# A change to a kernel

A Trainium2 kernel in Tile for eight cores. Each change is traced through the code before it is run; then its result is given, and at the end why.

## The inputs

From the reference program:

~~~python
kernel_name = 'mk_adj_resnorm_d2_adj_128_f2acd6'
~~~

The reference program's inputs, by name, type and shape, before any split over the cores:

~~~text
x: bfloat16 [16, 1024, 128]
adj: bfloat16 [1024, 1024]
L0_gnn_others_weight: bfloat16 [128, 128]
L0_gnn_self_weight: bfloat16 [128, 128]
L0_gnn_att_weight: bfloat16 [256, 1]
L1_gnn_w3_w: bfloat16 [128, 256]
L1_gnn_w3_b: bfloat16 [128]
L1_gnn_u3_w: bfloat16 [128, 128]
L1_gnn_u3_b: bfloat16 [128]
L1_gnn_w4_w: bfloat16 [128, 256]
L1_gnn_w4_b: bfloat16 [128]
L1_gnn_w5_w: bfloat16 [128, 256]
L1_gnn_w5_b: bfloat16 [128]
L1_gnn_u5_w: bfloat16 [128, 128]
L1_gnn_u5_b: bfloat16 [128]
~~~

## The kernel

This version passes the check below. Lines that stand in the diff are not repeated here, as marked.

~~~python
import concourse.bass as bass
import concourse.tile as tile
from concourse import mybir
from concourse.masks import make_identity
from concourse.libnrt import ArmIdentity
from concourse.kernels.custom_comms.operand import get_peer_info
BF = mybir.dt.bfloat16
HF = mybir.dt.float16
F32 = mybir.dt.float32
ALU = mybir.AluOpType
ACT = mybir.ActivationFunctionType
AX = mybir.AxisListType
B, N, D, T = 2, 1024, 128, 8
STEPS = 5
CLAMP = 60.0
PHYS = {a.logical: a.pa for a in (ArmIdentity(k, n=128) for k in range(128))}
def input_shard_spec():
    return {"x": (("core_a", "core_b", "hbm"), None, None)}
def kernel(tc, ins, outs):
    nc = tc.nc
    out = outs[0]
    with (
        tc.sbuf_pool(name="const", bufs=1) as cp,
        tc.sbuf_pool(name="work", bufs=2) as wp,
        tc.psum_pool(name="ps", bufs=8) as pp,
    ):
        def bank(dt=F32):
            return pp.tile([128, 512 if dt == F32 else 1024], dt, tag="ps", name="ps")
        xn = []
        for b in range(B):
            t = cp.tile([128, T, D], BF, name=f"xn{b}")
            nc.sync.dma_start(out=t[:].rearrange("p (h t) d -> p h (t d)", h=2),
                              in_=ins["x"][b].rearrange("(h p t) d -> p h (t d)", h=2, t=4))
            xn.append(t)
        wo = cp.tile([128, 128], BF, name="wo")
        nc.scalar.dma_start(out=wo[:], in_=ins["L0_gnn_others_weight"][:, :])
        att = cp.tile([128, 2], BF, name="att")
        nc.scalar.dma_start(out=att[:], in_=ins["L0_gnn_att_weight"][:, :].rearrange("(c f) o -> f (c o)", c=2))
        wself = cp.tile([128, 128], BF, name="wself")
        nc.scalar.dma_start(out=wself[:], in_=ins["L0_gnn_self_weight"][:, :])
        adj = cp.tile([128, T, N], BF, name="adj")
        adj_v = ins["adj"][:, :].rearrange("(h p t) m -> p h t m", h=2, t=4)
# ... lines 43 to 293 stand in the diff
        out_v = out[:, :, :].rearrange("(r b) (h p t) d -> b p r h (t d)", b=B, t=4, h=2)
        land = [adj[:].rearrange("p r (h f) -> p h r f", h=2), maskT[:].rearrange("p r (h f) -> p h r f", h=2)]
        land = [adj[:].rearrange("p r f -> p (r f)").rearrange("p (h r f) -> p h r f", h=2, r=8),
                maskT[:].rearrange("p r f -> p (r f)").rearrange("p (h r f) -> p h r f", h=2, r=8)]
        def send(cc, b, hh, o):
            recv = cc.sems[b * 2 + hh]
            for arm in tc.SwitchCoreId([mybir.EngineType.Pool, mybir.EngineType.SP], n=128):
                me = arm.logical % 8
                peers = [PHYS[arm.logical - me + r] for r in range(8)]
                if me != 0:
                    info = get_peer_info(peers[me], peers[0])
                    cc.remote_dma(land[b][:, hh, me, :], o, remote_sem=recv, pid=info.peer_pid, routing_id=info.peer_routing_id,
                                  dma_engine_mask=info.peer_dma_mask)
                else:
                    total = sum(bin(get_peer_info(peers[r], peers[0]).peer_dma_mask).count("1") for r in range(1, 8))
                    cc.wait_entry_barrier(synchronizes=[land[b][:, hh, 1:8, :]])
# ... lines 310 to 340 stand in the diff
~~~

## The check

Each version is built for the chip and then run in the instruction-level simulator with its race detector on. The run must end, and the outputs must be finite and agree with the reference within bounds. A version can fail by a data race, a semaphore race, a deadlock, NaN or inf, wrong values, a read of memory that it has not written, or a refusal by the build. The simulator fills memory that was never written with NaN and refuses most reads of bytes that still belong to an earlier tile. Tile gives a tile its slot at its first write; tiles of one tag take their slots in the order in which the code first writes them, while other ready work may be reordered; a deadlock over slots is found when the kernel is built. The race detector takes semaphore waits and drains, with what follows from them, as order. Queue order serves between TensorE's matmuls and transposes, except in the row-tile case below; on another engine it does not order a compute instruction's write after an earlier compute instruction's read, whatever the distance. It also counts as data races, when nothing orders them, two engines on one PSUM bank and 32-partition quadrant, reads included; two matmuls from different row tiles of one tiling mode into one bank and quadrant; and two Pool instructions in which different Q7 cores both read or both write the same 16 partitions, the cores being counted from each operand's start partition. A wait on an engine's compute instruction covers its earlier compute instructions. Most reads of SBUF or PSUM bytes last written under another tensor's name are refused, padding included.

## Change 1, to the kernel above

~~~diff
--- before.py
+++ after.py
@@ -43,251 +43,316 @@
         for t in range(T):
             nc.sync.dma_start(out=adj[:, t, :], in_=adj_v[:, t // 4, t % 4, :])
         wl = cp.tile([128, 3, 256], BF, name="wl")
+        ul = cp.tile([128, 2, 128], BF, name="ul")
+        bl = cp.tile([128, 5], BF, name="bl")
         for i, k in enumerate(("w3", "w4", "w5")):
-            nc.gpsimd.dma_start(out=wl[:, i, :], in_=ins[f"L1_gnn_{k}_w"][:, :])
-        ul = cp.tile([128, 2, 128], BF, name="ul")
+            nc.sync.dma_start(out=wl[:, i, :], in_=ins[f"L1_gnn_{k}_w"][:, :])
         for i, k in enumerate(("u3", "u5")):
-            nc.gpsimd.dma_start(out=ul[:, i, :], in_=ins[f"L1_gnn_{k}_w"][:, :])
-        bl = cp.tile([128, 5], BF, name="bl")
+            nc.sync.dma_start(out=ul[:, i, :], in_=ins[f"L1_gnn_{k}_w"][:, :])
         for i, k in enumerate(("w3", "w4", "w5", "u3", "u5")):
-            nc.gpsimd.dma_start(out=bl[:, i:i + 1], in_=ins[f"L1_gnn_{k}_b"][:].rearrange("(p o) -> p o", o=1))
+            nc.sync.dma_start(out=bl[:, i:i + 1], in_=ins[f"L1_gnn_{k}_b"][:].rearrange("(p o) -> p o", o=1))
         ident = cp.tile([128, 128], BF, name="ident")
-        make_identity(nc, ident[:])
         identh = cp.tile([128, 128], HF, name="identh")
-        nc.gpsimd.tensor_copy(identh[:], ident[:])
         identf = cp.tile([128, 128], F32, name="identf")
-        nc.gpsimd.tensor_copy(identf[:], ident[:])
         ones4 = cp.tile([4, 128], F32, name="ones4")
-        nc.gpsimd.memset(ones4[:], 1.0)
         ones1 = cp.tile([128, 1], BF, name="ones1")
-        nc.gpsimd.memset(ones1[:], 1.0)
         coef = cp.tile([4, 4], F32, name="coef")
-        nc.gpsimd.memset(coef[:], 0.0)
-        for c0, k0, v in ((0, 0, 0.5), (0, 2, -0.5), (2, 0, 1.0), (2, 2, 1.0)):
-            nc.gpsimd.affine_select(out=coef[:, c0:c0 + 2], in_=coef[:, c0:c0 + 2], compare_op=ALU.not_equal, fill=v,
-                                    base=-k0, pattern=[[-1, 2]], channel_multiplier=1)
-        eps = cp.tile([128, 1], F32, name="eps")
-        nc.gpsimd.memset(eps[:], 1e-5)
-        nc.scalar.preload_act_table_set("natural_log_exp_and_others")
+        def constants():
+            make_identity(nc, ident[:])
+            nc.gpsimd.tensor_copy(identf[:], ident[:])
+            nc.gpsimd.memset(ones4[:], 1.0)
+            nc.gpsimd.memset(ones1[:], 1.0)
+            nc.gpsimd.memset(coef[:], 0.0)
+            for c0, k0, v in ((0, 0, 0.5), (0, 2, -0.5), (2, 0, 1.0), (2, 2, 1.0)):
+                nc.gpsimd.affine_select(out=coef[:, c0:c0 + 2], in_=coef[:, c0:c0 + 2], compare_op=ALU.not_equal, fill=v,
+                                        base=-k0, pattern=[[-1, 2]], channel_multiplier=1)
+            nc.gpsimd.tensor_copy(identh[:], ident[:])
         def transposes(srcs, dt=BF):
             ps = bank(dt)
             idt = {BF: ident, HF: identh}[dt]
             for i, s in enumerate(srcs):
                 nc.tensor.transpose(ps[:, i * 128:(i + 1) * 128], s, idt[:])
             return ps
-        ps = transposes([wo[:]])
-        woT = cp.tile([128, 128], BF, name="woT")
-        nc.vector.tensor_copy(woT[:], ps[:, 0:128])
-        ps = bank()
-        nc.tensor.matmul(ps[:, 0:2], lhsT=woT[:], rhs=att[:], start=True, stop=True)
-        wv = cp.tile([128, 3], F32, name="wv")
-        nc.vector.tensor_copy(wv[:, 0:2], ps[:, 0:2])
-        nc.vector.tensor_tensor(wv[:, 2:3], wv[:, 0:1], wv[:, 1:2], ALU.add)
-        whi = cp.tile([128, 3], BF, name="whi")
-        nc.vector.tensor_copy(whi[:], wv[:])
-        wlo = cp.tile([128, 3], F32, name="wlo")
-        nc.vector.tensor_tensor(wlo[:], wv[:], whi[:], ALU.subtract)
-        wr = cp.tile([128, 2, 2, 2], BF, name="wr")
-        for part, src in ((0, whi), (1, wlo)):
-            nc.vector.tensor_copy(wr[:, :, 0, part], src[:, 2:3].to_broadcast([128, 2]))
-            nc.vector.tensor_copy(wr[:, :, 1, part], src[:, 0:2])
-        xT, hf, xr = [], [], []
-        psS = bank()
-        for b in range(B):
-            ps = transposes([xn[b][:, t, :] for t in range(T)])
-            t = cp.tile([128, N], BF, name=f"xT{b}")
-            nc.vector.tensor_copy(t[:], ps[:])
-            xT.append(t)
-            xk = cp.tile([128, 2, 4, 2, 64], BF, name=f"xk{b}")
-            for hp in range(2):
-                nc.scalar.copy(xk[:, hp], ps[:].rearrange("d (h t pp hp) -> d hp t h pp", h=2, t=4, hp=2)[:, hp])
-            for k in range(8):
-                o = (b * 8 + k) * 4
-                nc.tensor.matmul(psS[:, o:o + 4], lhsT=xk[:, k // 4, k % 4].rearrange("d h p -> d (h p)"), rhs=wr[:, k % 2].rearrange("d a c -> d (a c)"), start=True, stop=True)
-        red = cp.tile([128, B, 4, 2, 2], F32, name="red")
-        nc.vector.tensor_reduce(red[:].rearrange("p b t e k -> p (b t e k)"), psS[:, 0:64].rearrange("p (c two) -> p c two", two=2), AX.X, ALU.add)
-        raw = cp.tile([128, B, 3, 4], F32, name="raw")
-        for e in range(2):
-            nc.vector.tensor_copy(raw[:, :, e, :], red[:, :, :, e, 0])
-        nc.vector.tensor_tensor(raw[:, :, 2, :], red[:, :, :, 0, 1], red[:, :, :, 1, 1], ALU.add)
-        sc = cp.tile([128, B, 12], F32, name="sc")
-        rawf = raw[:].rearrange("p b k t -> p b (k t)")
-        nc.vector.scalar_tensor_tensor(sc[:], rawf, 0.1, rawf, ALU.mult, ALU.max)
-        st4 = cp.tile([128, 4], F32, name="st4")
-        nc.vector.tensor_reduce(st4[:, 0:2], sc[:], AX.X, ALU.max)
-        nc.vector.tensor_reduce(st4[:, 2:4], sc[:], AX.X, ALU.min, negate=True)
-        ps = bank()
-        nc.tensor.transpose(ps[0:4, 0:128], st4[:], identf[:])
-        r4 = cp.tile([4, 1], F32, name="r4")
-        nc.vector.tensor_reduce(r4[:], ps[0:4, 0:128], AX.X, ALU.max)
-        c4 = cp.tile([4, 4], F32, name="c4")
-        nc.vector.tensor_scalar(c4[:], coef[:], r4[:], None, ALU.mult)
-        ps = bank()
-        nc.tensor.matmul(ps[:, 0:4], lhsT=ones4[:], rhs=c4[:], start=True, stop=True)
-        CR = cp.tile([128, 4], F32, name="CR")
-        nc.vector.tensor_copy(CR[:], ps[:, 0:4])
-        ex = cp.tile([128, B, 12], F32, name="ex")
-        for b in range(B):
-            nc.vector.tensor_scalar(ex[:, b], sc[:, b], CR[:, b:b + 1], CLAMP, ALU.subtract, ALU.min)
-        nc.vector.tensor_scalar(ex[:], ex[:], -CLAMP, None, ALU.max)
-        exb = cp.tile([128, B, 3, 4], BF, name="exb")
-        nc.scalar.activation(exb[:].rearrange("p b k t -> p b (k t)"), ex[:], ACT.Exp)
-        eo = cp.tile([128, B, 3, 4], F32, name="eo")
-        nc.vector.tensor_copy(eo[:], exb[:])
-        for b in range(B):
-            h = cp.tile([128, T, 128], F32, name=f"hf{b}")
-            x2 = cp.tile([128, T, 128], F32, name=f"xr{b}")
-            for hh in range(2):
-                ps = bank()
-                for i in range(4):
-                    s = hh * 4 + i
-                    nc.tensor.matmul(ps[:, i * 128:(i + 1) * 128], lhsT=xT[b][:, s * 128:(s + 1) * 128], rhs=wo[:], start=True, stop=True)
-                nc.scalar.copy(h[:, hh * 4:hh * 4 + 4, :].rearrange("p t d -> p (t d)"), ps[:])
-            for hh in range(2):
-                ps = bank()
-                for i in range(4):
-                    s = hh * 4 + i
-                    nc.tensor.matmul(ps[:, i * 128:(i + 1) * 128], lhsT=xT[b][:, s * 128:(s + 1) * 128], rhs=wself[:], start=True, stop=True)
-                f = slice(hh * 4, hh * 4 + 4)
-                nc.vector.tensor_tensor(x2[:, f, :].rearrange("p t d -> p (t d)"), ps[:], xn[b][:, f, :].rearrange("p t d -> p (t d)"), ALU.add)
-            hf.append(h)
-            xr.append(x2)
+        hf = [cp.tile([128, T, 128], F32, name=f"hf{b}") for b in range(B)]
+        xr = [cp.tile([128, T, 128], F32, name=f"xr{b}") for b in range(B)]
+        xT = [cp.tile([128, N], BF, name=f"xT{b}") for b in range(B)]
         adjT = cp.tile([128, T, N], BF, name="adjT")
         maskT = cp.tile([128, T, N], BF, name="maskT")
-        psZ = bank()
-        for t in range(T):
-            av = adj[:, t, :].rearrange("p (h q s) -> p h s q", h=2, s=4)
-            ps = transposes([av[:, s // 4, s % 4, :] for s in range(T)])
-            dst = adjT[:, :, t * 128:(t + 1) * 128]
-            nc.scalar.copy(dst, ps[:].rearrange("q (s p) -> q s p", s=T))
-            nc.vector.tensor_scalar(maskT[:, :, t * 128:(t + 1) * 128], dst, 0.0, None, ALU.is_gt)
-            mn = wp.tile([128, N], BF, name="mn", bufs=3)
-            nc.vector.tensor_scalar(mn[:], adj[:, t, :], 0.0, None, ALU.is_gt)
-            mv = mn[:].rearrange("p (h q s) -> p h s q", h=2, s=4)
-            for s in range(T):
-                o = psZ[:, s * 3:s * 3 + 2] if t < 4 else psZ[:, s * 3 + 2:s * 3 + 3]
-                r = exb[:, :, s // 4, t] if t < 4 else ones1[:]
-                nc.tensor.matmul(o, lhsT=mv[:, s // 4, s % 4, :], rhs=r, start=(t == 0 and s == 0), stop=(t == T - 1 and s == T - 1), skip_group_check=True)
-        zz = cp.tile([128, T, 3], F32, name="zz")
-        nc.vector.tensor_copy(zz[:].rearrange("p s c -> p (s c)"), psZ[:, 0:24])
+        mn = cp.tile([128, T, N], BF, name="mn")
+        exb = cp.tile([128, B, 3, 4], BF, name="exb")
+        eo = cp.tile([128, B, 3, 4], F32, name="eo")
         rz = cp.tile([128, B, 2, T], F32, name="rz")
-        cg = cp.tile([128, B, T], F32, name="cg")
-        for b in range(B):
-            gb = eo[:, b, 2, :].unsqueeze(1).to_broadcast([128, 2, 4])
-            c8 = cg[:, b].rearrange("p (h s) -> p h s", h=2)
-            nc.vector.tensor_tensor(c8, zz[:, :, 2].rearrange("p (h s) -> p h s", h=2), gb, ALU.mult)
-            nc.vector.tensor_tensor(cg[:, b], cg[:, b], zz[:, :, b], ALU.add)
-        nc.vector.tensor_scalar(cg[:], cg[:], 1e-30, None, ALU.max)
-        nc.vector.reciprocal(rz[:, :, 0, :], cg[:])
-        for b in range(B):
-            gb = eo[:, b, 2, :].unsqueeze(1).to_broadcast([128, 2, 4])
-            nc.vector.tensor_tensor(rz[:, b, 1].rearrange("p (h s) -> p h s", h=2), rz[:, b, 0].rearrange("p (h s) -> p h s", h=2), gb, ALU.mult)
-        wsum = cp.tile([128, 3, 128], F32, name="wsum")
-        nc.vector.tensor_tensor(wsum[:], wl[:, :, 0:128], wl[:, :, 128:256], ALU.add)
-        wbf = cp.tile([128, 5, 128], HF, name="wbf")
-        nc.vector.tensor_copy(wbf[:, 0, :], wsum[:, 1, :])
-        nc.vector.tensor_tensor(wbf[:, 1, :], wsum[:, 0, :], wsum[:, 1, :], ALU.subtract)
-        nc.vector.tensor_copy(wbf[:, 2, :], wsum[:, 2, :])
-        nc.vector.tensor_copy(wbf[:, 3:5, :], ul[:])
-        ps = transposes([wbf[:, i, :] for i in range(5)], HF)
         wT = cp.tile([128, 5, 128], HF, name="wT")
-        nc.vector.tensor_copy(wT[:].rearrange("p a b -> p (a b)"), ps[:, 0:640])
         W4, D34, W5, U3, U5 = (wT[:, i, :] for i in range(5))
         bias = cp.tile([128, 3], F32, name="bias")
-        nc.vector.tensor_tensor(bias[:, 0:2], bl[:, 0:2], bl[:, 3:4].to_broadcast([128, 2]), ALU.add)
-        nc.vector.tensor_tensor(bias[:, 2:3], bl[:, 2:3], bl[:, 4:5], ALU.add)
-        def layernorm(y, dst, T=T):
-            st = wp.tile([128, T, 6], F32, name="st")
-            mv = wp.tile([128, T, 2], F32, name="mv")
-            rs = wp.tile([128, T], F32, name="rs")
-            nm = wp.tile([128, T], F32, name="nm")
-            for t in range(T):
-                nc.vector.bn_stats(st[:, t, :], y[:, t, :])
-                nc.vector.bn_aggr(mv[:, t, :], st[:, t, :])
-            lv = wp.tile([128, T], F32, name="lv")
-            nc.scalar.activation(lv[:], mv[:, :, 1], ACT.Ln, bias=eps[:])
-            nc.scalar.activation(rs[:], lv[:], ACT.Exp, scale=-0.5)
-            nc.vector.scalar_tensor_tensor(nm[:], mv[:, :, 0], -1.0, rs[:], ALU.mult, ALU.mult)
-            for t in range(T):
-                if t % 2 == 0:
-                    nc.vector.tensor_scalar(dst[:, t, :], y[:, t, :], mv[:, t, 0:1], rs[:, t:t + 1], ALU.subtract, ALU.mult)
+        hp = [cp.tile([128, 2, T, 128], BF, name=f"hp{b}") for b in range(B)]
+        h0 = [cp.tile([128, T, 128], HF, name=f"h0{b}") for b in range(B)]
+        hT, hN = [None] * B, [None] * B
+        def moments(y, mv, ts):
+            for i, t in enumerate(ts):
+                st = wp.tile([128, 6], F32, name="st", bufs=8)
+                nc.vector.bn_stats(st[:], y(t))
+                nc.vector.bn_aggr(mv[:, i, :], st[:])
+        def rstd(mv):
+            n = mv.shape[1]
+            rs = wp.tile([128, 2, n], F32, name=f"rs{n}", bufs=4)
+            nc.gpsimd.tensor_scalar(rs[:, 0, :], mv[:, :, 1], 1e-5, -0.5, ALU.add, ALU.pow)
+            nc.gpsimd.tensor_tensor(rs[:, 1, :], mv[:, :, 0], rs[:, 0, :], ALU.mult)
+            nc.gpsimd.tensor_scalar(rs[:, 1, :], rs[:, 1, :], -1.0, None, ALU.mult)
+            return rs
+        def normalize(dst, src, rs, i, on_act):
+            if on_act:
+                nc.scalar.activation(dst, src, ACT.Identity, bias=rs[:, 1, i:i + 1], scale=rs[:, 0, i:i + 1])
+            else:
+                nc.vector.tensor_scalar(dst, src, rs[:, 0, i:i + 1], rs[:, 1, i:i + 1], ALU.mult, ALU.add)
+        E = mybir.EngineType
+        with tc.manual_schedule(engines={E.PE, E.DVE, E.Activation, E.Pool}):
+            nc.scalar.preload_act_table_set("exp_and_others")
+            constants()
+            psw = transposes([wo[:]])
+            woT = cp.tile([128, 128], BF, name="woT")
+            nc.vector.tensor_copy(woT[:], psw[:, 0:128])
+            psx = [transposes([xn[0][:, t, :] for t in range(T)])]
+            psa = bank()
+            nc.tensor.matmul(psa[:, 0:2], lhsT=woT[:], rhs=att[:], start=True, stop=True)
+            wv = cp.tile([128, 3], F32, name="wv")
+            nc.vector.tensor_copy(wv[:, 0:2], psa[:, 0:2])
+            nc.vector.tensor_tensor(wv[:, 2:3], wv[:, 0:1], wv[:, 1:2], ALU.add)
+            whi = cp.tile([128, 3], BF, name="whi")
+            nc.vector.tensor_copy(whi[:], wv[:])
+            wlo = cp.tile([128, 3], F32, name="wlo")
+            nc.vector.tensor_tensor(wlo[:], wv[:], whi[:], ALU.subtract)
+            wr = cp.tile([128, 2, 2, 2], BF, name="wr")
+            for part, src in ((0, whi), (1, wlo)):
+                nc.vector.tensor_copy(wr[:, :, 0, part], src[:, 2:3].to_broadcast([128, 2]))
+                nc.vector.tensor_copy(wr[:, :, 1, part], src[:, 0:2])
+            psx.append(transposes([xn[1][:, t, :] for t in range(T)]))
+            psS = bank()
+            for b in range(B):
+                xk = cp.tile([128, 2, 4, 2, 64], BF, name=f"xk{b}")
+                for half in range(2):
+                    nc.scalar.copy(xk[:, half], psx[b][:].rearrange("d (h t pp hp) -> d hp t h pp", h=2, t=4, hp=2)[:, half])
+                nc.vector.tensor_copy(xT[b][:], psx[b][:])
+                for k in range(8):
+                    o = (b * 8 + k) * 4
+                    nc.tensor.matmul(psS[:, o:o + 4], lhsT=xk[:, k // 4, k % 4].rearrange("d h p -> d (h p)"), rhs=wr[:, k % 2].rearrange("d a c -> d (a c)"),
+                                     start=True, stop=True)
+            def proj(b, w):
+                for hh in range(2):
+                    ps = bank()
+                    for i in range(4):
+                        s = hh * 4 + i
+                        nc.tensor.matmul(ps[:, i * 128:(i + 1) * 128], lhsT=xT[b][:, s * 128:(s + 1) * 128], rhs=w[:], start=True, stop=True)
+                    f = slice(hh * 4, hh * 4 + 4)
+                    if w is wo:
+                        nc.scalar.copy(hf[b][:, f, :].rearrange("p t d -> p (t d)"), ps[:])
+                    else:
+                        nc.vector.tensor_tensor(xr[b][:, f, :].rearrange("p t d -> p (t d)"), ps[:], xn[b][:, f, :].rearrange("p t d -> p (t d)"), ALU.add)
+            def natural_mask(t):
+                nc.vector.tensor_scalar(mn[:, t, :], adj[:, t, :], 0.0, None, ALU.is_gt)
+            def flip_adj(t, on_act=True):
+                av = adj[:, t, :].rearrange("p (h q s) -> p h s q", h=2, s=4)
+                ps = transposes([av[:, s // 4, s % 4, :] for s in range(T)])
+                dst = adjT[:, :, t * 128:(t + 1) * 128]
+                src = ps[:].rearrange("q (s p) -> q s p", s=T)
+                if on_act:
+                    nc.scalar.copy(dst, src)
                 else:
-                    nc.scalar.activation(dst[:, t, :], y[:, t, :], ACT.Identity, bias=nm[:, t:t + 1], scale=rs[:, t:t + 1])
-        hT, hN, h0 = [None] * B, [None] * B, [None] * B
-        def l0_out(b):
-            hp = cp.tile([128, 2, T, 128], BF, name=f"hp{b}")
+                    nc.vector.tensor_copy(dst, src)
+            def flip_mask(t):
+                nc.vector.tensor_scalar(maskT[:, :, t * 128:(t + 1) * 128], adjT[:, :, t * 128:(t + 1) * 128], 0.0, None, ALU.is_gt)
+            red = cp.tile([128, B, 4, 2, 2], F32, name="red")
+            nc.vector.tensor_reduce(red[:].rearrange("p b t e k -> p (b t e k)"), psS[:, 0:64].rearrange("p (c two) -> p c two", two=2), AX.X, ALU.add)
+            raw = cp.tile([128, B, 3, 4], F32, name="raw")
+            for e in range(2):
+                nc.vector.tensor_copy(raw[:, :, e, :], red[:, :, :, e, 0])
+            nc.vector.tensor_tensor(raw[:, :, 2, :], red[:, :, :, 0, 1], red[:, :, :, 1, 1], ALU.add)
+            sc = cp.tile([128, B, 12], F32, name="sc")
+            rawf = raw[:].rearrange("p b k t -> p b (k t)")
+            nc.vector.scalar_tensor_tensor(sc[:], rawf, 0.1, rawf, ALU.mult, ALU.max)
+            st4 = cp.tile([128, 4], F32, name="st4")
+            nc.vector.tensor_reduce(st4[:, 0:2], sc[:], AX.X, ALU.max)
+            nc.vector.tensor_reduce(st4[:, 2:4], sc[:], AX.X, ALU.min, negate=True)
+            ps4 = bank()
+            nc.tensor.transpose(ps4[0:4, 0:128], st4[:], identf[:])
+            natural_mask(0)
+            r4 = cp.tile([4, 1], F32, name="r4")
+            nc.vector.tensor_reduce(r4[:], ps4[0:4, 0:128], AX.X, ALU.max)
+            c4 = cp.tile([4, 4], F32, name="c4")
+            nc.vector.tensor_scalar(c4[:], coef[:], r4[:], None, ALU.mult)
+            psc = bank()
+            nc.tensor.matmul(psc[:, 0:4], lhsT=ones4[:], rhs=c4[:], start=True, stop=True)
+            natural_mask(1)
+            CR = cp.tile([128, 4], F32, name="CR")
+            nc.vector.tensor_copy(CR[:], psc[:, 0:4])
+            ex = cp.tile([128, B, 12], F32, name="ex")
+            for b in range(B):
+                nc.vector.tensor_scalar(ex[:, b], sc[:, b], CR[:, b:b + 1], CLAMP, ALU.subtract, ALU.min)
+            nc.vector.tensor_scalar(ex[:], ex[:], -CLAMP, None, ALU.max)
+            nc.scalar.activation(exb[:].rearrange("p b k t -> p b (k t)"), ex[:], ACT.Exp)
+            flip_adj(0)
+            proj(0, wo)
+            proj(1, wo)
+            proj(0, wself)
+            natural_mask(2)
+            proj(1, wself)
+            nc.vector.tensor_copy(eo[:], exb[:])
+            nc.scalar.preload_act_table_set("sigmoid_and_others")
+            psZ = bank()
+            def denom(t):
+                mv = mn[:, t, :].rearrange("p (h q s) -> p h s q", h=2, s=4)
+                for s in range(T):
+                    o = psZ[:, s * 3:s * 3 + 2] if t < 4 else psZ[:, s * 3 + 2:s * 3 + 3]
+                    r = exb[:, :, s // 4, t] if t < 4 else ones1[:]
+                    nc.tensor.matmul(o, lhsT=mv[:, s // 4, s % 4, :], rhs=r, start=(t == 0 and s == 0), stop=(t == T - 1 and s == T - 1), skip_group_check=True)
+            flip_adj(1)
+            denom(0)
+            flip_mask(0)
+            natural_mask(3)
+            denom(1)
+            flip_adj(2)
+            flip_mask(1)
+            natural_mask(4)
+            denom(2)
+            denom(3)
+            flip_adj(3)
+            flip_mask(2)
+            natural_mask(5)
+            denom(4)
+            flip_adj(4)
+            flip_mask(3)
+            natural_mask(6)
+            denom(5)
+            flip_adj(5)
+            denom(6)
+            natural_mask(7)
+            denom(7)
+            zz = cp.tile([128, T, 3], F32, name="zz")
+            nc.vector.tensor_copy(zz[:].rearrange("p s c -> p (s c)"), psZ[:, 0:24])
+            cg = cp.tile([128, B, T], F32, name="cg")
+            for b in range(B):
+                gb = eo[:, b, 2, :].unsqueeze(1).to_broadcast([128, 2, 4])
+                c8 = cg[:, b].rearrange("p (h s) -> p h s", h=2)
+                nc.vector.tensor_tensor(c8, zz[:, :, 2].rearrange("p (h s) -> p h s", h=2), gb, ALU.mult)
+                nc.vector.tensor_tensor(cg[:, b], cg[:, b], zz[:, :, b], ALU.add)
+            nc.vector.tensor_scalar(cg[:], cg[:], 1e-27, None, ALU.max)
+            nc.vector.reciprocal(rz[:, :, 0, :], cg[:])
+            for b in range(B):
+                gb = eo[:, b, 2, :].unsqueeze(1).to_broadcast([128, 2, 4])
+                nc.vector.tensor_tensor(rz[:, b, 1].rearrange("p (h s) -> p h s", h=2), rz[:, b, 0].rearrange("p (h s) -> p h s", h=2), gb, ALU.mult)
+            def scaled(b, k, hh, eng):
+                f = slice(hh * 4, hh * 4 + 4)
+                eng.tensor_tensor(hp[b][:, k, f, :], hf[b][:, f, :], rz[:, b, k, f].unsqueeze(2).to_broadcast([128, 4, 128]), ALU.mult)
+            def l0_mm(b):
+                pt = [bank(), bank()]
+                for e in range(2):
+                    for t in range(4):
+                        for s in range(4):
+                            nc.tensor.matmul(pt[e][:, t * 128:(t + 1) * 128], lhsT=maskT[:, e * 4 + s, t * 128:(t + 1) * 128], rhs=hp[b][:, 0, e * 4 + s, :],
+                                             start=(s == 0), stop=(s == 3))
+                pb = bank()
+                for t in range(4):
+                    for s in range(T):
+                        nc.tensor.matmul(pb[:, t * 128:(t + 1) * 128], lhsT=maskT[:, s, 512 + t * 128:512 + (t + 1) * 128], rhs=hp[b][:, 1, s, :],
+                                         start=(s == 0), stop=(s == T - 1))
+                return pt, pb
+            scaled(0, 0, 0, nc.vector)
             for hh in range(2):
-                f = slice(hh * 4, hh * 4 + 4)
-                nc.vector.tensor_tensor(hp[:, 0, f, :], hf[b][:, f, :], rz[:, b, 0, f].unsqueeze(2).to_broadcast([128, 4, 128]), ALU.mult)
-                nc.gpsimd.tensor_tensor(hp[:, 1, f, :], hf[b][:, f, :], rz[:, b, 1, f].unsqueeze(2).to_broadcast([128, 4, 128]), ALU.mult)
-            y = wp.tile([128, T, 128], F32, name="y")
-            pt = [bank(), bank()]
-            for e in range(2):
+                scaled(0, 1, hh, nc.gpsimd)
+            scaled(0, 0, 1, nc.vector)
+            flip_adj(6)
+            flip_adj(7)
+            for t in range(4, T):
+                flip_mask(t)
+            for hh in range(2):
+                scaled(1, 0, hh, nc.vector)
+            for hh in range(2):
+                scaled(1, 1, hh, nc.gpsimd)
+            pA = l0_mm(0)
+            wbf = cp.tile([128, 5, 128], HF, name="wbf")
+            wsum = cp.tile([128, 3, 128], F32, name="wsum")
+            def l1_weights():
+                nc.gpsimd.tensor_tensor(wsum[:], wl[:, :, 0:128], wl[:, :, 128:256], ALU.add)
+                nc.gpsimd.tensor_copy(wbf[:, 0, :], wsum[:, 1, :])
+                nc.gpsimd.tensor_tensor(wbf[:, 1, :], wsum[:, 0, :], wsum[:, 1, :], ALU.subtract)
+                nc.gpsimd.tensor_copy(wbf[:, 2, :], wsum[:, 2, :])
+                nc.gpsimd.tensor_copy(wbf[:, 3:5, :], ul[:])
+                nc.gpsimd.tensor_tensor(bias[:, 0:2], bl[:, 0:2], bl[:, 3:4].to_broadcast([128, 2]), ALU.add)
+                nc.gpsimd.tensor_tensor(bias[:, 2:3], bl[:, 2:3], bl[:, 4:5], ALU.add)
+            def l0_y(b, pt, pb):
+                y = wp.tile([128, T, 128], F32, name="y")
+                mv = [wp.tile([128, 4, 2], F32, name="mv", bufs=8) for _ in range(2)]
                 for t in range(4):
-                    for s in range(4):
-                        nc.tensor.matmul(pt[e][:, t * 128:(t + 1) * 128], lhsT=maskT[:, e * 4 + s, t * 128:(t + 1) * 128], rhs=hp[:, 0, e * 4 + s, :],
-                                         start=(s == 0), stop=(s == 3))
-            for e in range(2):
+                    nc.vector.scalar_tensor_tensor(y[:, t, :], pt[0][:, t * 128:(t + 1) * 128], eo[:, b, 0, t:t + 1], xr[b][:, t, :], ALU.mult, ALU.add)
                 for t in range(4):
-                    nc.vector.scalar_tensor_tensor(y[:, t, :], pt[e][:, t * 128:(t + 1) * 128], eo[:, b, e, t:t + 1], (xr[b] if e == 0 else y)[:, t, :], ALU.mult, ALU.add)
-            pb = bank()
-            for t in range(4):
-                for s in range(T):
-                    nc.tensor.matmul(pb[:, t * 128:(t + 1) * 128], lhsT=maskT[:, s, 512 + t * 128:512 + (t + 1) * 128], rhs=hp[:, 1, s, :],
-                                     start=(s == 0), stop=(s == T - 1))
-            nc.vector.tensor_tensor(y[:, 4:8, :].rearrange("p t d -> p (t d)"), pb[:], xr[b][:, 4:8, :].rearrange("p t d -> p (t d)"), ALU.add)
-            h = cp.tile([128, T, 128], HF, name=f"h0{b}")
-            layernorm(y, h)
-            h0[b] = h
-            hN[b] = h
-            ps = transposes([h[:, t, :] for t in range(T)], HF)
+                    nc.vector.scalar_tensor_tensor(y[:, t, :], pt[1][:, t * 128:(t + 1) * 128], eo[:, b, 1, t:t + 1], y[:, t, :], ALU.mult, ALU.add)
+                    if t:
+                        moments(lambda k: y[:, k, :], mv[0][:, t - 1:t], [t - 1])
+                moments(lambda k: y[:, k, :], mv[0][:, 3:4], [3])
+                rs = [rstd(mv[0])]
+                nc.vector.tensor_tensor(y[:, 4:8, :].rearrange("p t d -> p (t d)"), pb[:], xr[b][:, 4:8, :].rearrange("p t d -> p (t d)"), ALU.add)
+                for t in range(4):
+                    normalize(h0[b][:, t, :], y[:, t, :], rs[0], t, True)
+                moments(lambda k: y[:, k, :], mv[1], range(4, 8))
+                rs.append(rstd(mv[1]))
+                for t in range(4):
+                    normalize(h0[b][:, 4 + t, :], y[:, 4 + t, :], rs[1], t, t % 2 == 0)
+                hN[b] = h0[b]
+            pB = l0_mm(1)
+            l0_y(0, *pA)
+            l1_weights()
+            psw = transposes([wbf[:, i, :] for i in range(5)], HF)
+            nc.scalar.copy(wT[:].rearrange("p a b -> p (a b)"), psw[:, 0:640])
+            l0_y(1, *pB)
+        def flip_in(b):
+            ps = transposes([h0[b][:, t, :] for t in range(T)], HF)
             ht = wp.tile([128, N], HF, name=f"hT{b}")
             nc.scalar.copy(ht[:], ps[:])
             hT[b] = ht
-        def agg(b):
-            mT = wp.tile([128, N], BF, name=f"mT{b}")
-            for hh in range(2):
-                c = slice(hh * 512, (hh + 1) * 512)
+        CS = [slice(0, 512), slice(512, 1024)]
+        class Gate:
+            def __init__(self, b):
+                self.b, self.h = b, hT[b]
+                self.new = wp.tile([128, N], HF, name=f"hT{b}")
+                self.mT = wp.tile([128, N], BF, name=f"mT{b}")
+                self.pr, self.ph, self.rh, self.z = [None] * 2, [None] * 2, [None] * 2, [None] * 2
+            def agg(self, hh):
                 pm = bank()
                 for s in range(T):
-                    nc.tensor.matmul(pm[:], lhsT=hN[b][:, s, :], rhs=adjT[:, s, c], start=(s == 0), stop=(s == T - 1))
-                nc.vector.tensor_copy(mT[:, c], pm[:])
-            return mT
-        def gates(b, mT):
-            h = hT[b]
-            new = wp.tile([128, N], HF, name=f"hT{b}")
-            cs = [slice(hh * 512, (hh + 1) * 512) for hh in range(2)]
-            pr, ph, rh, z = [None] * 2, [None] * 2, [None] * 2, [None] * 2
-            for hh, c in enumerate(cs):
-                pr[hh] = bank()
-                nc.tensor.matmul(pr[hh][:], lhsT=U3, rhs=h[:, c], start=True, stop=False)
-                nc.tensor.matmul(pr[hh][:], lhsT=W4, rhs=mT[:, c], start=False, stop=True)
+                    nc.tensor.matmul(pm[:], lhsT=hN[self.b][:, s, :], rhs=adjT[:, s, CS[hh]], start=(s == 0), stop=(s == T - 1))
+                nc.vector.tensor_copy(self.mT[:, CS[hh]], pm[:])
+            def reset(self, hh):
+                c, h = CS[hh], self.h
+                self.pr[hh] = bank()
+                nc.tensor.matmul(self.pr[hh][:], lhsT=U3, rhs=h[:, c], start=True, stop=False)
+                nc.tensor.matmul(self.pr[hh][:], lhsT=W4, rhs=self.mT[:, c], start=False, stop=True)
                 r = wp.tile([128, 512], HF, name="r", bufs=4)
-                nc.scalar.activation(r[:], pr[hh][:], ACT.Sigmoid, bias=bias[:, 1:2])
-                rh[hh] = wp.tile([128, 512], HF, name="rh", bufs=4)
-                nc.vector.tensor_tensor(rh[hh][:], r[:], h[:, c], ALU.mult)
-            for hh, c in enumerate(cs):
-                ph[hh] = bank()
-                nc.tensor.matmul(ph[hh][:], lhsT=W5, rhs=mT[:, c], start=True, stop=False)
-            for hh, c in enumerate(cs):
-                nc.tensor.matmul(pr[hh][:], lhsT=D34, rhs=mT[:, c], start=False, stop=True, skip_group_check=True)
-                z[hh] = wp.tile([128, 512], HF, name="z", bufs=4)
-                nc.scalar.activation(z[hh][:], pr[hh][:], ACT.Sigmoid, bias=bias[:, 0:1])
-            for hh, c in enumerate(cs):
-                nc.tensor.matmul(ph[hh][:], lhsT=U5, rhs=rh[hh][:], start=False, stop=True)
+                nc.scalar.activation(r[:], self.pr[hh][:], ACT.Sigmoid, bias=bias[:, 1:2])
+                self.rh[hh] = wp.tile([128, 512], HF, name="rh", bufs=4)
+                nc.vector.tensor_tensor(self.rh[hh][:], r[:], h[:, c], ALU.mult)
+            def cand(self, hh):
+                self.ph[hh] = bank()
+                nc.tensor.matmul(self.ph[hh][:], lhsT=W5, rhs=self.mT[:, CS[hh]], start=True, stop=False)
+            def update(self, hh):
+                nc.tensor.matmul(self.pr[hh][:], lhsT=D34, rhs=self.mT[:, CS[hh]], start=False, stop=True, skip_group_check=True)
+                self.z[hh] = wp.tile([128, 512], HF, name="z", bufs=4)
+                nc.scalar.activation(self.z[hh][:], self.pr[hh][:], ACT.Sigmoid, bias=bias[:, 0:1])
+            def mix(self, hh):
+                c, h = CS[hh], self.h
+                nc.tensor.matmul(self.ph[hh][:], lhsT=U5, rhs=self.rh[hh][:], start=False, stop=True)
                 hv = wp.tile([128, 512], HF, name="hv", bufs=4)
-                nc.scalar.activation(hv[:], ph[hh][:], ACT.Tanh, bias=bias[:, 2:3])
+                nc.scalar.activation(hv[:], self.ph[hh][:], ACT.Tanh, bias=bias[:, 2:3])
                 d = wp.tile([128, 512], HF, name="d", bufs=4)
                 nc.vector.tensor_tensor(d[:], hv[:], h[:, c], ALU.subtract)
-                nc.vector.tensor_tensor(d[:], d[:], z[hh][:], ALU.mult)
-                nc.vector.tensor_tensor(new[:, c], d[:], h[:, c], ALU.add)
-            hT[b] = new
-        def flip(b, last):
+                nc.vector.tensor_tensor(d[:], d[:], self.z[hh][:], ALU.mult)
+                nc.vector.tensor_tensor(self.new[:, c], d[:], h[:, c], ALU.add)
+            def gates(self):
+                for f in (self.reset, self.cand, self.update, self.mix):
+                    f(0)
+                    f(1)
+                hT[self.b] = self.new
+        def flip(b):
             ps = transposes([hT[b][:, t * 128:(t + 1) * 128] for t in range(T)], HF)
-            if last:
-                y = wp.tile([128, T, 128], F32, name="y")
-                nc.vector.tensor_tensor(y[:].rearrange("p t d -> p (t d)"), ps[:], h0[b][:].rearrange("p t d -> p (t d)"), ALU.add)
-                return y
             nw = wp.tile([128, T, 128], HF, name=f"hN{b}")
             nc.vector.tensor_copy(nw[:].rearrange("p t d -> p (t d)"), ps[:])
             hN[b] = nw
@@ -310,31 +375,54 @@
                     cc.wait_inc(recv, total, acquire=[land[b][:, hh, 1:8, :]])
                     nc.sync.dma_start(out=out_v[b][:, 0:1, hh], in_=o.unsqueeze(1))
                     nc.sync.dma_start(out=out_v[b][:, 1:8, hh], in_=land[b][:, hh, 1:8, :])
-        def finish(cc, b):
-            h = hT[b]
-            for hh in range(2):
-                ps = transposes([h[:, (hh * 4 + t) * 128:(hh * 4 + t + 1) * 128] for t in range(4)], HF)
-                y = wp.tile([128, 4, 128], F32, name="y2")
-                nc.vector.tensor_tensor(y[:].rearrange("p t d -> p (t d)"), ps[:, 0:512],
-                                        h0[b][:, hh * 4:hh * 4 + 4, :].rearrange("p t d -> p (t d)"), ALU.add)
-                o = cp.tile([128, 4, 128], BF, name=f"o{b}{hh}")
-                layernorm(y, o, 4)
-                send(cc, b, hh, o[:].rearrange("p t d -> p (t d)"))
-        l0_out(0)
-        l0_out(1)
-        m = agg(0)
+        def finish(cc, g, hh):
+            b = g.b
+            ps = bank()
+            nc.tensor.matmul(ps[:], lhsT=identh[:], rhs=h0[b][:, hh * 4:hh * 4 + 4, :].rearrange("p t d -> p (t d)"), start=True, stop=False)
+            for t in range(4):
+                c = (hh * 4 + t) * 128
+                nc.tensor.matmul(ps[:, t * 128:(t + 1) * 128], lhsT=g.new[:, c:c + 128], rhs=identh[:], start=False, stop=(t == 3), skip_group_check=True)
+            mv = wp.tile([128, 4, 2], F32, name="mv", bufs=8)
+            moments(lambda t: ps[:, t * 128:(t + 1) * 128], mv, range(4))
+            rs = rstd(mv)
+            o = cp.tile([128, 4, 128], BF, name=f"o{b}{hh}")
+            for t in range(4):
+                normalize(o[:, t, :], ps[:, t * 128:(t + 1) * 128], rs, t, t % 2 == 1)
+            send(cc, b, hh, o[:].rearrange("p t d -> p (t d)"))
+        g = [None, None]
+        flip_in(0)
+        flip_in(1)
+        g[0] = Gate(0)
+        g[0].agg(0)
+        g[0].agg(1)
         with tc.collective(replica_groups=[list(range(8))], shared_outs=[adj[:], maskT[:]], sems=4) as cc:
-            for k in range(STEPS):
-                last = k == STEPS - 1
-                gates(0, m)
-                m = agg(1)
-                if last:
-                    finish(cc, 0)
-                else:
-                    flip(0, False)
-                gates(1, m)
-                if not last:
-                    m = agg(0)
-                    flip(1, False)
-                else:
-                    finish(cc, 1)
+            for k in range(STEPS - 1):
+                for b in range(B):
+                    g[b].gates()
+                    if k == STEPS - 2 and b == 1:
+                        break
+                    g[1 - b] = Gate(1 - b)
+                    g[1 - b].agg(0)
+                    g[1 - b].agg(1)
+                    flip(b)
+            g0 = Gate(0)
+            with tc.manual_schedule(engines={E.PE, E.DVE, E.Activation}):
+                g0.agg(0)
+                g0.agg(1)
+                flip(1)
+                g1 = Gate(1)
+                g0.gates()
+                g1.agg(0)
+                finish(cc, g0, 0)
+                g1.reset(0)
+                g1.cand(0)
+                g1.update(0)
+                finish(cc, g0, 1)
+                g1.agg(1)
+                g1.mix(0)
+                g1.reset(1)
+                g1.cand(1)
+                g1.update(1)
+                finish(cc, g1, 0)
+                g1.mix(1)
+                finish(cc, g1, 1)
~~~

### Trace

1. Hunk 1, loads and constants: L1 weights move from the `gpsimd` to the `sync` queue; constants move into `constants()`; `eps` goes; `hf, xr, xT, mn, exb, eo, rz, hp, h0` are allocated up front, `mn` as `[128, T, N]`.
 Hunk 1, layer 0: the work sits in `tc.manual_schedule` over PE, DVE, Activation and Pool, cut into `flip_adj`, `natural_mask`, `denom`, `l0_mm` and `l0_y`. Layernorm becomes `moments`/`rstd`/`normalize`, with `pow` on Pool.
 Hunk 1, gates: class `Gate`; tags `hT{b}`, `mT{b}`, `r`, `rh`, `z`, `hv`, `d`, and PSUM tag `ps` (8).
 Hunk 2: `finish` adds the residual in PSUM, and the last step runs in a second manual section without Pool.

2. Space. Large const tiles in KiB: `xn` 4, `adj`/`adjT`/`maskT`/`mn` 64, `hf` 8, `xr` 8, `xT` 4, `hp` 8, `h0` 4, `xk` 4, `o` 4, weights about 8. Work: `y` 8, `hT` 8, `mT` 8, `hN` 8, five tags of 4×1 KiB 20. That is about 170 against roughly 208.

3. Is every mask and flip issued before its reader, now that the order is by hand? `natural_mask` covers 0,1 in the softmax chain, 2 between the projections, then 3 to 7. `flip_adj` covers 0 to 7. `flip_mask` covers 0,1,2,3, then `for t in range(4, T)`. `denom` covers 0 to 7. `denom(3)` stands after `natural_mask(3)`, and `denom(7)` after `natural_mask(7)`. `l0_mm(0)` follows the last `flip_mask`. Nothing is skipped.

4. Can fixed queues wait in a ring? Start: PE transposes `wo`, then xn[0], then waits on `woT`, which DVE copies from the first bank. The `psS` matmuls wait on `xk` (Act) and `wr` (DVE), both issued earlier there. PE's `psc` matmul waits on `c4`, behind only `natural_mask(0)`, which needs a DMA. Middle: DVE `flip_mask(2)` waits on Act's copy of flip 2; PE issues that flip after `denom(1)`, which needs `natural_mask(1)`, earlier on DVE. `flip_mask(3)` needs PE past `denom(3)`, hence `natural_mask(3)`, also earlier. End: `zz` needs `denom(7)`, whose mask precedes it. No ring.

5. Slots of `ps`, in first-write order: psw 1, psx0 2, psa 3, psx1 4, psS 5, ps4 6, psc 7, flip0 8, projections 9 to 16, flip1 17, `psZ` 18 (its first write is `denom(0)`), flips 2 to 5 as 19 to 22, flips 6 and 7 as 23 and 24, `l0_mm(0)` 25 to 27, `l0_mm(1)` 28 to 30, weight transposes 31. Tile 9 needs tile 1 freed by the `woT` copy. Tile 17 needs one of tiles 9 to 16 freed, as tile 9 is by Act's copy, ahead of flip 1's copy. `psZ` is freed by `zz`, which waits on `denom(7)`, issued earlier on PE. At tile 31 six layer-0 banks may be live, so one of the two others serves after the flip copies. Closed.

6. PE's weight transposes wait for `wbf` from Pool. Pool's order is `scaled`, the two `rstd` of b=0, `l1_weights`, then the `rstd` of b=1. Those first `rstd` need DVE moments of banks 25 to 27, already written by PE. Act copies `psw` after the b=0 normalizes, which need only those `rstd`. No ring.

7. Accumulation. The Trainium skill's PSUM page says a starting matmul clears written bits over the whole bank and written quadrants. In `psZ` only t=0, s=0 starts; other columns overwrite, then add, and flips between use other banks. In `l0_mm`, each 128-column group runs its s loop to the end before the next starts. Finished groups keep their data.

8. Arithmetic of the norm. `rs[:, 0]` is (var+1e-5)^-0.5; `rs[:, 1]` is mean times that, then negated; `normalize` forms y·rs0+rs1. `mv.shape[1]` is 4 at every `rstd`. Is Pool legal there? `mv` and `rs` are SBUF fp32, and all of `l1_weights` and `scaled` touch SBUF only. PSUM reads go to DVE (`bn_stats`) and Act. The Trainium skill does not say whether Pool's `tensor_scalar` takes `pow`; nothing printed refuses it. Every Pool operand starts at partition 0, so each core keeps its own partitions.

9. Recurrence. k=0, b=0: `g[0].gates()` sets hT[0]; `Gate(1)` captures the flip_in hT[1] and aggregates h0[1]; `flip(0)` renews hN[0]. b=1: gates, then `Gate(0)` captures hT[0] and reads renewed hN[0]; `flip(1)`. k=3, b=1 breaks after the gates; `g0 = Gate(0)` takes hT[0] after four steps, and `flip(1)` precedes `Gate(1)` and its agg. Each batch gets four gates plus one, so five steps.

10. Last section. Order of new banks: agg 2, flip 1, g0 pr0/pr1/ph0/ph1, g1 pm, finish F0, g1 pr0, ph0, F1, pm, pr1, ph1, F2, F3. By F1 at most F0, F1, pr0, ph0 and unreleased g0 banks remain. The latter free on Act sigmoid and tanh issued before F0's normalizes. For `update(0)`, D34 waits on Act's `r`, after F0's normalizes; those need Pool `rstd`, which needs DVE moments issued earlier. Does the Pool switch in `send` block this? Core 0 may sit in `cc.wait_inc(recv, total, ...)` before the next `rstd`, but peers need only its entry barrier, which precedes that wait. So it is delay, not a cycle.

11. `hT1` has two slots: `g1.mix(0)` first writes the sixth tile over the fourth, whose readers (`flip` and the previous gate) are done. `r`, `rh`, `z`, `hv` and `d` have four slots and each gate uses two.

12. `finish`: the identity matmul starts 512 columns with h0, then four blocks add `g.new[:, c:c+128]` transposed, fp16 operands into fp32. `identh` is filled in `constants()`. DVE and Act both read the bank; Tile orders same-bank pairs of two engines. `adj` and `maskT` are landing buffers: their local reads end in layer 0, and `wait_entry_barrier(synchronizes=...)` names them. `mn` and `adjT` are not landed on.

13. Riskiest new access: the manual order's bank reuse, closed by the counts in steps 5 and 10. What remains open is the builder's view of `pow` on Pool and of a switch inside a manual section. Both look regular, and the forecast is a pass.

Verdict before the run: it passes the check (chance of passing: 77 in 100).

### Result

The version was refused by the build.

~~~text
AssertionError: tensor_scalar on nc.gpsimd: op0=add and op1=pow must each be one of bypass, add, subtract, mult, max, min, is_equal, is_gt, is_ge, is_le, is_lt, the Pool engine's TENSOR_SCALAR op set (neuron-cc: NCC_IXCG966 "Instruction engine check failed (Pool)"; a bit-vector op pair is a Vector-engine-only form there, NCC_IBIR766). not_equal and the bit-vector ops run on nc.vector.tensor_scalar; divide, pow, mod and abs_max on neither engine's tensor_scalar
~~~

## Trying a fix

The message names op0=add and op1=pow of a `tensor_scalar` on `nc.gpsimd`. The only such line is the first instruction of `rstd`, `nc.gpsimd.tensor_scalar(rs[:, 0, :], mv[:, :, 1], 1e-5, -0.5, ALU.add, ALU.pow)`. Change 1 put it in place of layernorm's Ln and Exp activations. `add` is in the listed Pool set and `pow` is not. The message also denies `pow` to `nc.vector.tensor_scalar`, so moving the line to DVE would not help. Step 8 raised the question and wrongly let it stand. All callers, `l0_y` and `finish`, share this helper. A repair must supply (var+1e-5)^-0.5 from legal instructions. Pool can keep the addition and the mean product, while Act computes exp(-0.5·ln(v)), as the passing kernel does. The other printed Pool `tensor_scalar` uses only `mult`.

~~~diff
--- before.py
+++ after.py
@@ -97,5 +97,7 @@
             n = mv.shape[1]
             rs = wp.tile([128, 2, n], F32, name=f"rs{n}", bufs=4)
-            nc.gpsimd.tensor_scalar(rs[:, 0, :], mv[:, :, 1], 1e-5, -0.5, ALU.add, ALU.pow)
+            nc.gpsimd.tensor_scalar(rs[:, 0, :], mv[:, :, 1], 1e-5, None, ALU.add)
+            nc.scalar.activation(rs[:, 0, :], rs[:, 0, :], ACT.Ln)
+            nc.scalar.activation(rs[:, 0, :], rs[:, 0, :], ACT.Exp, scale=-0.5)
             nc.gpsimd.tensor_tensor(rs[:, 1, :], mv[:, :, 0], rs[:, 0, :], ALU.mult)
             nc.gpsimd.tensor_scalar(rs[:, 1, :], rs[:, 1, :], -1.0, None, ALU.mult)
~~~

No `pow` remains, and the addition is in the listed set. No tile is added. Ln and Exp stand on Act directly before the normalizes that already waited for the same moments, so the fixed queues gain no ring. Pool's product now waits for Act, whose inputs come from earlier Pool and DVE work. Ln, Exp and Sigmoid need table switches, as before the change. The chief risk is a hidden fault around the switch in the second manual section or its bank order. Chance of passing: 72 in 100.

The patched version stopped with an error in the simulator.

~~~text
concourse.bass_interp.WorkerFailure: Worker process crashed during simulation: 1 (exit code 1), 2 (exit code 1), 3 (exit code 1), 4 (exit code 1), 5 (exit code 1), 6 (exit code 1), 7 (exit code 1), 8 (exit code 1)
Worker 1 raised RuntimeError: Attempt to read from psum tensor ps_1430 but that data is in the middle of an accumulation group.
(The other workers' errors are in this exception's `raised`, and on stderr.)
~~~

### A second try, on top of the first

The build fault is gone, and the simulator now shows one it had hidden: a read of `ps_1430` inside an open accumulation group. The number names no printed line, so the place follows from the flags. In `finish` the `identh` matmul opens 512 columns with `start=True, stop=False`. No later matmul without `skip_group_check=True` closes them, so `bn_stats` likely reads block 0 while its group is open. `psZ` skips in every matmul and passed before; `pr` closes its checked group at `W4`. Other groups stop before their reads. Change 1 added this residual. A repair can end each group over the columns it opened. Pairing both matmuls per 128-column block does so without any skip, as `l0_mm` does.

~~~diff
--- before.py
+++ after.py
@@ -381,8 +381,8 @@
             b = g.b
             ps = bank()
-            nc.tensor.matmul(ps[:], lhsT=identh[:], rhs=h0[b][:, hh * 4:hh * 4 + 4, :].rearrange("p t d -> p (t d)"), start=True, stop=False)
             for t in range(4):
                 c = (hh * 4 + t) * 128
-                nc.tensor.matmul(ps[:, t * 128:(t + 1) * 128], lhsT=g.new[:, c:c + 128], rhs=identh[:], start=False, stop=(t == 3), skip_group_check=True)
+                nc.tensor.matmul(ps[:, t * 128:(t + 1) * 128], lhsT=identh[:], rhs=h0[b][:, hh * 4 + t, :], start=True, stop=False)
+                nc.tensor.matmul(ps[:, t * 128:(t + 1) * 128], lhsT=g.new[:, c:c + 128], rhs=identh[:], start=False, stop=True)
             mv = wp.tile([128, 4, 2], F32, name="mv", bufs=8)
             moments(lambda t: ps[:, t * 128:(t + 1) * 128], mv, range(4))
~~~

Each block now opens and closes over the same 128 columns before the next starts, so every later read meets closed groups. A start clears only written bits, so finished blocks keep their sums. The operands and bank count are unchanged; three matmuls are added to each `finish`. The PE order keeps its dependencies, and `g.new` was already needed there. What remains is a mistaken location for `ps_1430`, or a race or wrong value that the stop concealed. Chance of passing: 80 in 100.

The patched version passed the check.

The run confirms both patches together, in the simulator only and not on a chip; the regrouping alone was not run. `pow` is cured: the root is now formed by legal instructions. The price is that Ln and Exp return to Act and that the single 512-column `identh` matmul becomes four. Closing that matmul with `stop=True`, in the manner of `W4` before `D34`, is another place, untried.

## Why change 1 failed

The refusal rests on the op set that the message prints for Pool's `tensor_scalar`; both ops have to belong to it. Before the change the reciprocal root came from `ACT.Ln` and `ACT.Exp`, so no `pow` stood in the kernel.

The simulator adds a second rule: data in PSUM may be read only when the checked accumulation group that was opened over it is closed. `skip_group_check=True` matmuls did not close the group that the unskipped `identh` matmul opened. Before the change, `finish` used plain transposes and added `h0` on DVE, so it had no open group. By the Trainium skill's PSUM page the last-matmul flag has no observable effect on trn2, and blocks added over set bits keep the same sums, so this second fault concerned the simulator's group tracking and not the values. The regrouping therefore only quiets the check: on trn2 both forms give the same sums. The first patch is the one that removes the refused `pow`.

On a chip. The build refuses this version, so no program exists and nothing reaches a chip.

The trace in hindsight. Step 8 reached the line and put the question, then closed it with "nothing printed refuses it". A missing rule was taken as permission. Step 13 named `pow` as open and still ranked bank reuse as the riskiest access. The printed code gave a warning: the kernel before the change used no `pow`, so the op was new.

Step 7 went through the groups of `psZ` and `l0_mm` but not that of `finish`. Step 12 saw the 512-column start and the four added blocks, and judged their values without asking which matmul closes the group before `bn_stats` reads it.

Step 10's claim that core 0 "may sit in `cc.wait_inc(recv, total, ...)` before the next `rstd`" is false: by default that call executes nothing and holds no engine, so it does not delay Pool's next `rstd` either. The step's conclusion that there is no cycle stands.

To carry over. When a change moves arithmetic to `nc.gpsimd.tensor_scalar`, check each of its ops against the Pool engine's set; `pow` is outside it, and an op new to the kernel stays unproved until such a rule is found. When it adds an accumulation in PSUM whose starting matmul does not set `skip_group_check=True`, find the matmul that closes the group over the columns to be read, before their first read.
